# A change to a kernel

A Trainium2 kernel in Tile for eight cores. Each change is traced through the code before it is run; then its result is given, and at the end why.

## The inputs

From the reference program:

~~~python
kernel_name = 'mk_early_fusion_d1_tok_img1024_r4_9262cf'
~~~

The reference program's inputs, by name, type and shape, before any split over the cores:

~~~text
x: bfloat16 [32, 3, 96, 96]
txt: bfloat16 [32, 77, 256]
L0_tok_ln1_g: bfloat16 [768]
L0_tok_ln1_b: bfloat16 [768]
L0_tok_W_proj: bfloat16 [768, 256]
L0_tok_b_proj: bfloat16 [256]
L0_tok_ln2_g: bfloat16 [256]
L0_tok_ln2_b: bfloat16 [256]
L0_tok_cls_token: bfloat16 [1, 1, 256]
L0_tok_pos_emb: bfloat16 [1, 37, 256]
L0_attn_ln_gamma: bfloat16 [256]
L0_attn_ln_beta: bfloat16 [256]
L0_attn_w_qkv: bfloat16 [256, 3072]
L0_attn_w_out: bfloat16 [1024, 256]
L0_ffn_gate_w: bfloat16 [16, 256]
L0_ffn_gate_b: bfloat16 [16]
L0_ffn_We1: bfloat16 [16, 256, 128]
L0_ffn_be1: bfloat16 [16, 128]
L0_ffn_We2: bfloat16 [16, 128, 256]
L0_ffn_be2: bfloat16 [16, 256]
L0_ffn_We3: bfloat16 [16, 256, 128]
L0_ffn_be3: bfloat16 [16, 128]
L0_ffn_ws1: bfloat16 [256, 256]
L0_ffn_bs1: bfloat16 [256]
L0_ffn_ws2: bfloat16 [256, 256]
L0_ffn_bs2: bfloat16 [256]
L0_ffn_ws3: bfloat16 [256, 256]
L0_ffn_bs3: bfloat16 [256]
~~~

## The kernel

This version passes the check below. Lines that stand in the diff are not repeated here, as marked.

~~~python
import numpy as np
import ml_dtypes
import concourse.bass as bass
from concourse import mybir
F32 = mybir.dt.float32
BF = mybir.dt.bfloat16
ACT = mybir.ActivationFunctionType
OP = mybir.AluOpType
AX = mybir.AxisListType
NI = 4
NT = 114
D = 256
NH = 16
NE = 16
TOK = NI * NT
# ... lines 16 to 72 stand in the diff
        we1 = wp.tile([128, NE, 2, 128], BF, name="we1")
        we3 = wp.tile([128, NE, 2, 128], BF, name="we3")
        we2 = wp.tile([128, NE, D], BF, name="we2")
        ws1 = wp.tile([128, 2, D], BF, name="ws1")
        ws3 = wp.tile([128, 2, D], BF, name="ws3")
        ws2 = wp.tile([128, 2, D], BF, name="ws2")
# ... lines 79 to 117 stand in the diff
            r0 += n
# ... lines 119 to 139 stand in the diff
            SY.dma_start(out=t_[:], in_=I[k].rearrange("(t p) n -> p t n", p=128))
        for q4 in range(2):
            e0, e1 = q4 * 8, q4 * 8 + 8
            SY.dma_start(out=we1[:, e0:e1], in_=I["ffn_We1"][e0:e1].rearrange("e (t p) i -> p e t i", p=128))
            SY.dma_start(out=we3[:, e0:e1], in_=I["ffn_We3"][e0:e1].rearrange("e (t p) i -> p e t i", p=128))
# ... lines 145 to 247 stand in the diff
        G.memset(mneg[:], 0.0)
# ... lines 249 to 280 stand in the diff
                for t in range(2):
# ... lines 282 to 308 stand in the diff
            mT = wk.tile([128, TOK], BF, name="mT")
            V.tensor_copy(mT[:], pm[:].rearrange("p i t -> p (i t)"))
            scT = bank("S", [128, 4, 512], bufs=1)
            for hh in range(4):
# ... lines 313 to 322 stand in the diff
                             vb[:, im, g * 4 + hh, :], start=True, stop=True)
                rc = st.tile([NT, 4], F32, name="rc")
                V.reciprocal(rc[:], po[0:NT, :, 64])
                V.tensor_tensor(Ot[:, im, g * 4:g * 4 + 4, :], po[0:NT, :, 0:64],
                                rc[:].unsqueeze(2).to_broadcast([NT, 4, 64]), OP.mult)
                pT = bank("aux", [128, 2, NT], BF)
                for t in range(2):
                    T.transpose(pT[:, t, :],
# ... lines 331 to 336 stand in the diff
        G.memset(xlT[:, :, :, NT:], 0.0)
        lg = ap_.tile([NT, NI, 16], F32, name="lg")
        for im in range(NI):
            pa = bank("mm", [128, 256])
            for kt in range(8):
                T.matmul(pa[:], OT[:, kt, im, :], wo[:, kt, :], start=(kt == 0), stop=(kt == 7))
            V.tensor_tensor(h[:, im, :], h[:, im, :], pa[0:NT], OP.add)
            bs = st.tile([128, 6], F32, name="bs")
# ... lines 345 to 351 stand in the diff
            V.tensor_copy(xh[:, 0], xf[:])
            G.tensor_tensor(xh[:, 1], xf[:], xh[:, 0], OP.subtract)
            for w_, dst in ((0, xfT), (1, xlT)):
                pt = bank("aux", [128, 2, NT], BF)
                for t in range(2):
                    T.transpose(pt[:, t, :], xh[:, w_, t * 128:(t + 1) * 128], ident[0:NT, 0:NT])
                S.copy(dst[:, :, im, 0:NT], pt[:])
            pl = bank("aux", [128, 16])
            n = 0
            for src in (xfT, xlT):
                for t in range(2):
                    T.matmul(pl[:], src[:, t, im, :], gwT[:, t, :], start=(n == 0), stop=(n == 3))
                    n += 1
            V.tensor_copy(lg[:, im, :], pl[0:NT])
        def bc16(t_):
            return t_[:].unsqueeze(2).to_broadcast([NT, NI, 16])
        mx = st.tile([NT, NI], F32, name="mx")
        V.tensor_reduce(mx[:], lg[:], AX.X, OP.max)
        V.tensor_tensor(lg[:], lg[:], bc16(mx), OP.subtract)
        ex = ap_.tile([NT, NI, 16], F32, name="ex")
        S.activation(ex[:], lg[:], ACT.Exp)
        sm = st.tile([NT, NI], F32, name="sm")
        V.tensor_reduce(sm[:], ex[:], AX.X, OP.add)
        V.reciprocal(sm[:], sm[:])
        V.tensor_tensor(ex[:], ex[:], bc16(sm), OP.mult)
        sb = ap_.tile([NT, NI, 16], F32, name="sb")
        V.tensor_tensor(sb[:], ex[:], gb[:].unsqueeze(1).to_broadcast([NT, NI, 16]), OP.add)
        s2 = sb[:].rearrange("p i (q two) -> p (i q) two", two=2)
        psum_ = ap_.tile([NT, NI * 8], F32, name="psum_")
        pmax_ = ap_.tile([NT, NI * 8], F32, name="pmax_")
        V.tensor_tensor(psum_[:], s2[:, :, 0], s2[:, :, 1], OP.add)
        V.tensor_tensor(pmax_[:], s2[:, :, 0], s2[:, :, 1], OP.max)
        a2 = psum_[:].rearrange("p (q two) -> p q two", two=2)
        b2 = pmax_[:].rearrange("p (q two) -> p q two", two=2)
        gs = ap_.tile([NT, NI * 4], F32, name="gs")
        gt = ap_.tile([NT, NI * 4], F32, name="gt")
        V.tensor_tensor(gs[:], a2[:, :, 0], a2[:, :, 1], OP.max)
        V.tensor_tensor(gt[:], b2[:, :, 0], b2[:, :, 1], OP.add)
        V.tensor_tensor(gs[:], gs[:], gt[:], OP.max)
        g2 = gs[:].rearrange("p (q two) -> p q two", two=2)
        hi = ap_.tile([NT, NI * 2], F32, name="hi")
        lo = ap_.tile([NT, NI * 2], F32, name="lo")
        V.tensor_tensor(hi[:], g2[:, :, 0], g2[:, :, 1], OP.max)
        V.tensor_tensor(lo[:], g2[:, :, 0], g2[:, :, 1], OP.min)
        hi2 = hi[:].rearrange("p (i two) -> p i two", two=2)
        lo2 = lo[:].rearrange("p (i two) -> p i two", two=2)
        th = ap_.tile([NT, NI], F32, name="th")
        tl = ap_.tile([NT, NI], F32, name="tl")
        V.tensor_tensor(th[:], hi2[:, :, 0], hi2[:, :, 1], OP.min)
        V.tensor_tensor(tl[:], lo2[:, :, 0], lo2[:, :, 1], OP.max)
        V.tensor_tensor(th[:], th[:], tl[:], OP.max)
        drop = ap_.tile([NT, NI, 4], F32, name="drop")
        V.tensor_tensor(drop[:], gs[:].rearrange("p (i q) -> p i q", q=4),
                        th[:].unsqueeze(2).to_broadcast([NT, NI, 4]), OP.is_lt)
        V.tensor_scalar(drop[:], drop[:], -1e30, None, OP.mult)
        V.tensor_tensor(sb[:].rearrange("p i (q f) -> p (i q) f", f=4),
                        sb[:].rearrange("p i (q f) -> p (i q) f", f=4),
                        drop[:].rearrange("p i q -> p (i q)").unsqueeze(2).to_broadcast([NT, NI * 4, 4]), OP.add)
        cw = ap_.tile([NT, NI, 17], BF, name="cw")
        V.memset(cw[:], 1.0)
        cT = ap_.tile([17, PADC], BF, name="cT")
        G.memset(cT[:, TOK:], 0.0)
        pc4 = bank("aux", [17, NI, NT], BF)
        for im in range(NI):
            t8 = st.tile([NT, 8], F32, name="t8")
            V.max(t8[:], sb[:, im, :])
            V.scalar_tensor_tensor(cw[:, im, 0:16], sb[:, im, :], t8[:, 1:2], ex[:, im, :], OP.is_ge, OP.mult)
            T.transpose(pc4[:, im, :], cw[:, im, :], ident[0:NT, 0:NT])
        V.tensor_copy(cT[:, 0:TOK], pc4[:].rearrange("p i t -> p (i t)"))
        cd = nc.dram_tensor("cd", [16, TOK], BF)
        SY.dma_start(out=cd[:, :], in_=cT[0:16, 0:TOK])
        cB = ap_.tile([128, NE, TOK], BF, name="cB")
        for q4 in range(4):
            SY.dma_start(out=cB[:, q4 * 4:q4 * 4 + 4, :],
# ... lines 426 to 474 stand in the diff
~~~

## The check

Each version is built for the chip and then run in the instruction-level simulator with its race detector on. The run must end, and the outputs must be finite and agree with the reference within bounds. A version can fail by a data race, a semaphore race, a deadlock, NaN or inf, wrong values, a read of memory that it has not written, or a refusal by the build. The simulator fills memory that was never written with NaN and refuses most reads of bytes that still belong to an earlier tile. Tile gives a tile its slot at its first write; tiles of one tag take their slots in the order in which the code first writes them, while other ready work may be reordered; a deadlock over slots is found when the kernel is built. The race detector takes semaphore waits and drains, with what follows from them, as order. Queue order serves between TensorE's matmuls and transposes, except in the row-tile case below; on another engine it does not order a compute instruction's write after an earlier compute instruction's read, whatever the distance. It also counts as data races, when nothing orders them, two engines on one PSUM bank and 32-partition quadrant, reads included; two matmuls from different row tiles of one tiling mode into one bank and quadrant; and two Pool instructions in which different Q7 cores both read or both write the same 16 partitions, the cores being counted from each operand's start partition. A wait on an engine's compute instruction covers its earlier compute instructions. Most reads of SBUF or PSUM bytes last written under another tensor's name are refused, padding included.

## Change 1, to the kernel above

~~~diff
--- before.py
+++ after.py
@@ -16,57 +16,45 @@
 PADC = 472
 EPS = 1e-5
 SHARD = ("core_a", "core_b", "hbm")
-EVEN = list(range(1, 37)) + [0] + list(range(37, 114))
-ODD = list(range(37, 101)) + list(range(1, 37)) + [0] + list(range(101, 114))
-ORDER = [EVEN, ODD]
-P0 = [0, 64]
+ORDER = list(range(1, 37)) + [0] + list(range(37, 114))
+NP = 36
 def input_shard_spec():
     return {"x": (SHARD, None, None, None), "txt": (SHARD, None, None)}
-def _rope_tables():
+def _consts():
     inv = 1.0 / 10000.0 ** (np.arange(0, 64, 2, dtype=np.float64) / 64)
-    cos = np.zeros((128, TOK), np.float32)
-    sin = np.zeros((128, 2, TOK), np.float32)
-    for img in range(NI):
-        ref = np.array(ORDER[img % 2])
-        p = np.maximum(ref - 1, 0).astype(np.float64)
-        ang = inv[:, None] * p[None, :]
-        for h in range(4):
-            cos[32 * h:32 * h + 32, img * NT:(img + 1) * NT] = np.cos(ang)
-            sin[32 * h:32 * h + 32, 0, img * NT:(img + 1) * NT] = -np.sin(ang)
-            sin[32 * h:32 * h + 32, 1, img * NT:(img + 1) * NT] = np.sin(ang)
-    return np.concatenate([cos, sin.reshape(128, 2 * TOK)], axis=1).astype(ml_dtypes.bfloat16)
-def _consts():
-    ident = np.eye(128, dtype=np.float32)
-    sel = np.zeros((128, 128), np.float32)
+    p = np.maximum(np.array(ORDER) - 1, 0).astype(np.float64)
+    ang = np.tile(inv[:, None] * p[None, :], (4, 1))
+    ident = np.eye(128)
+    sel = np.zeros((128, 128))
     sel[::32, :] = 1.0
-    return np.concatenate([ident, sel], axis=1).astype(ml_dtypes.bfloat16)
+    sel2 = np.zeros((128, 128))
+    sel2[100, :] = 1.0
+    parts = [ident, sel, sel2, np.cos(ang), -np.sin(ang), np.sin(ang)]
+    return np.concatenate(parts, axis=1).astype(np.float32).astype(ml_dtypes.bfloat16)
 def kernel(tc, ins, outs):
     nc = tc.nc
     out = outs[0]
     T, V, S, G, SY = nc.tensor, nc.vector, nc.scalar, nc.gpsimd, nc.sync
     I = {k.replace("L0_", ""): v[:] for k, v in ins.items()}
-    rope_d = nc.inline_tensor(_rope_tables(), name="ropetab")
     cst_d = nc.inline_tensor(_consts(), name="csttab")
     with tc.tile_pool(name="w", bufs=1) as wp, \
             tc.tile_pool(name="a", bufs=1) as ap_, \
             tc.tile_pool(name="wk", bufs=2) as wk, \
             tc.tile_pool(name="st", bufs=4) as st, \
             tc.psum_pool(name="ps", bufs=1) as ps:
-        XW = 16 + 72 * 96 + 464
-        x_sb = wp.tile([128, XW], BF, name="x_sb")
-        xsq = wp.tile([128, 460, 2], BF, name="xsq")
-        wpj = wp.tile([128, 6, 256], BF, name="wpj")
-        gW = wp.tile([128, 6, 258], BF, name="gW")
-        g1c = wp.tile([128, 6], BF, name="g1c")
-        g1f = wp.tile([128, 6], F32, name="g1f")
-        b1c = wp.tile([128, 6], BF, name="b1c")
-        b1b = wp.tile([128, 6, 128], BF, name="b1b")
+        x_sb = wp.tile([128, 1152 + 448], BF, name="x_sb")
+        xsq = wp.tile([128, 16 * 72 + 32], BF, name="xsq")
+        wpj = wp.tile([48, 16, 256], BF, name="wpj")
+        gW = wp.tile([128, 16, 258], BF, name="gW")
+        g1c = wp.tile([48, 2, 16], BF, name="g1c")
+        g1f = wp.tile([48, 16], F32, name="g1f")
         ones = wp.tile([128, 128], BF, name="ones")
         hb = wp.tile([NT, NI, D], BF, name="hb")
-        posz = wp.tile([NT, 2, D], BF, name="posz")
-        bc = wp.tile([128, 3, D], BF, name="bc")
-        cst = wp.tile([128, 256], BF, name="cst")
-        rope = wp.tile([128, 3 * TOK], BF, name="rope")
+        posz = wp.tile([NT, D], BF, name="posz")
+        posp = wp.tile([NP, D], BF, name="posp")
+        vec = wp.tile([1, 3, D], BF, name="vec")
+        gbr = wp.tile([1, 16], BF, name="gbr")
+        cst = wp.tile([128, 384 + 3 * NT], BF, name="cst")
         wq = wp.tile([128, 2, 3072], BF, name="wq")
         wr = wp.tile([128, 2, 4, 2, 2, 128], BF, name="wr")
         wo = wp.tile([128, 8, D], BF, name="wo")
@@ -79,39 +67,37 @@
         be2 = wp.tile([17, D], BF, name="be2")
         rows = wp.tile([40, 128], BF, name="rows")
         gw = wp.tile([16, D], BF, name="gw")
-        gb = wp.tile([NT, 16], BF, name="gb")
         ident = cst[:, 0:128]
         osel = cst[:, 128:256]
-        V.memset(x_sb[:, 6912:XW], 0.0)
-        V.memset(hb[0:36, 0::2, :], 0.0)
-        V.memset(hb[64:100, 1::2, :], 0.0)
-        V.memset(posz[:], 0.0)
+        sel2 = cst[:, 256:384]
+        xs = I["x"]
+        wsrc = I["tok_W_proj"].rearrange("(p j c) e -> c p j e", j=16, c=3)
+        V.memset(hb[0:36, :, :], 0.0)
+        G.memset(posz[:], 0.0)
         V.memset(ones[:], 1.0)
         V.memset(gW[:, :, 256:258], 1.0)
-        xs = I["x"]
+        V.memset(x_sb[:, 1152:1600], 1.0)
+        SY.dma_start(out=hb[37:114, :, :], in_=I["txt"].rearrange("b t d -> t b d"))
+        S.dma_start(out=cst[:], in_=cst_d[:])
+        cls = I["tok_cls_token"].rearrange("a b d -> (a b) d")
+        G.dma_start(out=hb[36:37, :, :], in_=cls.unsqueeze(1).to_broadcast([1, NI, D]))
+        G.dma_start(out=posz[36:37, :], in_=I["tok_pos_emb"][0, 0:1])
         with nc.allow_non_contiguous_dma(reason="patch layout"):
-            for sh in range(8):
-                eng = (SY, S, G)[sh % 3]
-                eng.dma_start(
-                    out=x_sb[sh::8, 16 - 2 * sh:16 - 2 * sh + 6912].rearrange("p (n w) -> p n w", w=96),
-                    in_=xs.rearrange("b c (h p) w -> p (b c h) w", p=16))
-            SY.dma_start(out=wpj[:], in_=I["tok_W_proj"].rearrange("(p r) e -> p r e", r=6))
-            G.dma_start(out=g1c[:], in_=I["tok_ln1_g"].rearrange("(p r) -> p r", r=6))
-            G.dma_start(out=b1c[:], in_=I["tok_ln1_b"].rearrange("(p r) -> p r", r=6))
-            txt = I["txt"]
-            te = txt.rearrange("(b two) t d -> two t b d", two=2)
-            SY.dma_start(out=hb[37:114, 0::2, :], in_=te[0])
-            S.dma_start(out=hb[0:64, 1::2, :], in_=te[1, 0:64])
-            S.dma_start(out=hb[101:114, 1::2, :], in_=te[1, 64:77])
-            cls = I["tok_cls_token"].rearrange("a b d -> (a b) d")
-            for par, sl in ((0, 36), (1, 100)):
-                for im in (0, 1):
-                    G.dma_start(out=hb[sl:sl + 1, par + 2 * im, :], in_=cls)
-                G.dma_start(out=posz[sl:sl + 1, par, :], in_=I["tok_pos_emb"][0, 0:1])
-                G.dma_start(out=posz[P0[par]:P0[par] + 36, par, :], in_=I["tok_pos_emb"][0, 1:37])
-            for i, k in enumerate(("tok_b_proj", "tok_ln2_g", "tok_ln2_b")):
-                G.dma_start(out=bc[:, i, :], in_=I[k].unsqueeze(0).to_broadcast([128, D]))
-        S.dma_start(out=cst[:], in_=cst_d[:])
+            for c in range(3):
+                SY.dma_start(out=wpj[c * 16:c * 16 + 16], in_=wsrc[c])
+            for c in range(3):
+                G.dma_start(out=g1c[c * 16:c * 16 + 16, 0, :],
+                            in_=I["tok_ln1_g"].rearrange("(p j c) -> c p j", j=16, c=3)[c])
+            for pr in range(2):
+                for b in range(2):
+                    for c in range(3):
+                        p = pr * 64 + c * 16
+                        (S if pr else SY).dma_start(
+                            out=x_sb[p:p + 16, b * 576:(b + 1) * 576].rearrange("p (h w) -> p h w", w=96),
+                            in_=xs[2 * pr + b, c].rearrange("(h p) w -> p h w", p=16))
+            for c in range(3):
+                G.dma_start(out=g1c[c * 16:c * 16 + 16, 1, :],
+                            in_=I["tok_ln1_b"].rearrange("(p j c) -> c p j", j=16, c=3)[c])
         r0 = 0
         for k, n in (("attn_ln_gamma", 2), ("attn_ln_beta", 2), ("ffn_bs1", 2), ("ffn_bs3", 2)):
             G.dma_start(out=rows[r0:r0 + n], in_=I[k].rearrange("(a b) -> a b", a=n))
@@ -119,21 +105,18 @@
         for k in ("ffn_be1", "ffn_be3"):
             G.dma_start(out=rows[r0:r0 + 16], in_=I[k])
             r0 += 16
+        for i, k in enumerate(("tok_b_proj", "tok_ln2_g", "tok_ln2_b")):
+            G.dma_start(out=vec[:, i, :], in_=I[k].unsqueeze(0))
+        G.dma_start(out=posp[:], in_=I["tok_pos_emb"][0, 1:37])
         qsrc = I["attn_w_qkv"].rearrange("(t p) n -> p t n", p=128)
-        for g in range(4):
+        for g in range(2):
             for o in (0, 1024):
-                SY.dma_start(out=wq[:, :, o + g * 256:o + (g + 1) * 256],
-                             in_=qsrc[:, :, o + g * 256:o + (g + 1) * 256])
-                for t in range(2):
-                    G.tensor_copy(wr[:, o // 1024, g, t].rearrange("p a (h d) -> p a h d", h=4),
-                                  wq[:, t, o + g * 256:o + (g + 1) * 256].rearrange(
-                                      "p (h a d) -> p a h d", h=4, a=2))
-            if g == 0:
-                SY.dma_start(out=rope[:], in_=rope_d[:])
-                SY.dma_start(out=wq[:, :, 2048:3072], in_=qsrc[:, :, 2048:3072])
+                SY.dma_start(out=wq[:, :, o + g * 512:o + (g + 1) * 512],
+                             in_=qsrc[:, :, o + g * 512:o + (g + 1) * 512])
+        SY.dma_start(out=wq[:, :, 2048:3072], in_=qsrc[:, :, 2048:3072])
         SY.dma_start(out=wo[:], in_=I["attn_w_out"].rearrange("(t p) n -> p t n", p=128))
         G.dma_start(out=gw[:], in_=I["ffn_gate_w"])
-        G.dma_start(out=gb[:], in_=I["ffn_gate_b"].unsqueeze(0).to_broadcast([NT, 16]))
+        G.dma_start(out=gbr[:], in_=I["ffn_gate_b"].unsqueeze(0))
         G.dma_start(out=be2[0:16], in_=I["ffn_be2"])
         G.dma_start(out=be2[16:17], in_=I["ffn_bs2"].unsqueeze(0))
         for t_, k in ((ws1, "ffn_ws1"), (ws3, "ffn_ws3"), (ws2, "ffn_ws2")):
@@ -145,103 +128,126 @@
             SY.dma_start(out=we2[:, e0:e1], in_=I["ffn_We2"][e0:e1].rearrange("e p d -> p e d"))
         def bank(tag, shape, dt=F32, bufs=2):
             return ps.tile(shape, dt, name=tag, tag=tag, bufs=bufs)
-        def rstd_of(var, scale, eps, rows_, nm):
-            ebias = epsb[0:rows_, eps]
+        mhalf = wp.tile([128, 1], F32, name="mhalf")
+        V.memset(mhalf[:], -0.5)
+        def rstd_of(var, scale, eps, n, nm):
             r = st.tile([128, 1], F32, name="rs_" + nm, tag="rs_" + nm)
-            S.activation(r[0:rows_], var, ACT.Ln, bias=ebias, scale=scale)
-            S.activation(r[0:rows_], r[0:rows_], ACT.Exp, scale=-0.5)
+            V.tensor_scalar(r[0:n], var, scale, eps, OP.mult, OP.add)
+            G.tensor_tensor(r[0:n], r[0:n], mhalf[0:n], OP.pow)
             return r
-        epst = wp.tile([128, 2], F32, name="epst")
-        V.memset(epst[:, 0:1], EPS)
-        V.memset(epst[:, 1:2], EPS * EPS)
-        class _E:
-            def __getitem__(self, k):
-                return epst[k[0], k[1]:k[1] + 1]
-        epsb = _E()
+        def stats(src, n, scale, eps, nm):
+            bs = st.tile([128, 6], F32, name="bs_" + nm)
+            V.bn_stats(bs[0:n], src)
+            mv = st.tile([128, 2], F32, name="mv_" + nm)
+            V.bn_aggr(mv[0:n], bs[0:n])
+            return mv, rstd_of(mv[0:n, 1:2], scale, eps, n, nm)
+        h = ap_.tile([NT, NI, D], F32, name="h")
+        for im in range(NI):
+            G.tensor_tensor(h[:, im, :], hb[:, im, :], posz[:], OP.add)
         pc = bank("aux", [128, 40], BF)
         T.transpose(pc[:], rows[:], ident[0:40, 0:40])
         cols = wp.tile([128, 40], F32, name="cols")
         V.tensor_copy(cols[:], pc[:])
-        pg = bank("aux", [128, 2, 16], BF)
-        for t in range(2):
-            T.transpose(pg[:, t, :], gw[:, t * 128:(t + 1) * 128], ident[0:16, 0:16])
-        gwT = wp.tile([128, 2, 16], BF, name="gwT")
-        V.tensor_copy(gwT[:], pg[:])
-        h = ap_.tile([NT, NI, D], F32, name="h")
-        for par in range(2):
-            p0 = P0[par]
-            G.tensor_tensor(posz[p0:p0 + 36, par, :], posz[p0:p0 + 36, par, :], bc[p0:p0 + 36, 2, :], OP.add)
+        xT = ap_.tile([128, 2, NI, 128], BF, name="xT")
+        G.memset(xT[:, :, :, NT:], 0.0)
+        def attn_in(im, n, lo):
+            mv, r = stats(h[0:n, im, :], n, 1.0 + EPS, EPS * EPS, "a")
+            xn = wk.tile([NT, D], BF, name="xn")
+            V.tensor_scalar(xn[0:n], h[0:n, im, :], mv[0:n, 0:1], r[0:n], OP.subtract, OP.mult)
+            pt = bank("aux", [128, 2, 128], BF)
+            for t in range(2):
+                T.transpose(pt[:, t, 0:n], xn[0:n, t * 128:(t + 1) * 128], ident[0:n, 0:n])
+            for t in range(2):
+                S.activation(xT[:, t, im, lo:n], pt[:, t, lo:n], ACT.Identity,
+                             bias=cols[:, 2 + t:3 + t], scale=cols[:, t:t + 1])
         for im in range(NI):
-            G.tensor_tensor(h[:, im, :], hb[:, im, :], posz[:, im % 2, :], OP.add)
-        V.tensor_copy(g1f[:], g1c[:])
-        for j in range(6):
-            V.tensor_scalar(gW[:, j, 0:256], wpj[:, j, :], g1f[:, j:j + 1], None, OP.mult)
-        G.tensor_copy(b1b[:], b1c[:].unsqueeze(2).to_broadcast([128, 6, 128]))
-        S.activation(xsq[:], x_sb[:, 16:16 + 7360].rearrange("p (n q) -> p n q", q=16)[:, :, 0:2], ACT.Square)
-        def xpatch(im, r):
-            o = 16 + (im * 3 + r % 3) * 576 + r // 3
-            return x_sb[:, o:o + 1009:16]
-        def sqpatch(im, r):
-            o = (im * 3 + r % 3) * 36
-            return xsq[:, o:o + 64, r // 3]
-        pG = bank("aux", [128, 2, 256])
-        for j in range(6):
-            T.matmul(pG[:, 0, :], ones[:, :], gW[:, j, 0:256], start=(j == 0), stop=(j == 5))
-        for j in range(6):
-            T.matmul(pG[:, 1, :], b1b[:, j, :], wpj[:, j, :], start=(j == 0), stop=(j == 5))
+            attn_in(im, NT, NP)
+        V.tensor_copy(g1f[:], g1c[:, 0, :])
+        for j in range(16):
+            if j % 8 < 5:
+                V.tensor_scalar(gW[0:48, j, 0:256], wpj[:, j, :], g1f[:, j:j + 1], None, OP.mult)
+            else:
+                S.activation(gW[0:48, j, 0:256], wpj[:, j, :], ACT.Copy, scale=g1f[:, j:j + 1])
+            if j % 8 == 7:
+                V.tensor_copy(gW[64:112, j - 7:j + 1, 0:256], gW[0:48, j - 7:j + 1, 0:256])
+        for pr in range(2):
+            p = pr * 64
+            src = x_sb[p:p + 48, 0:1152].rearrange("p (n q) -> p q n", q=16)
+            dst = xsq[p:p + 48, 0:1152].rearrange("p (q n) -> p q n", q=16)
+            if pr:
+                V.tensor_tensor(dst, src, src, OP.mult)
+            else:
+                S.activation(dst, src, ACT.Square)
+            V.memset(xsq[p:p + 48, 1152:], 0.0)
+        pB = bank("aux", [1, 256])
+        for j in range(16):
+            T.matmul(pB[:], g1c[:, 1, j:j + 1], wpj[:, j, :], start=(j == 0), stop=(j == 15))
+        bwh = wp.tile([1, 2, 256], BF, name="bwh")
+        V.tensor_copy(bwh[:, 0], pB[:])
+        V.tensor_tensor(bwh[:, 1], pB[:], bwh[:, 0], OP.subtract)
+        accs = [bank("mm", [128, 257]) for _ in range(2)]
+        for j in range(16):
+            for pr in range(2):
+                for b in range(2):
+                    o = b * 576 + j
+                    T.matmul(accs[pr][64 * b:64 * b + 64, :], x_sb[64 * pr:64 * pr + 48, o:o + 1009:16],
+                             gW[64 * pr:64 * pr + 48, j, 0:257], start=(j == 0), stop=(j == 15))
+        sqs = [bank("aux", [128, 1]) for _ in range(2)]
+        for j in range(16):
+            for pr in range(2):
+                for b in range(2):
+                    o = j * 72 + b * 36
+                    T.matmul(sqs[pr][64 * b:64 * b + 64, :], xsq[64 * pr:64 * pr + 48, o:o + 64],
+                             ones[64 * pr:64 * pr + 48, 0:1], start=(j == 0), stop=(j == 15))
+        g1h = wp.tile([128, 2, 256], BF, name="g1h")
+        V.tensor_copy(g1h[96:128, 0], accs[0][96:128, 0:256])
+        V.tensor_tensor(g1h[96:128, 1], accs[0][96:128, 0:256], g1h[96:128, 0], OP.subtract)
         G1B = wp.tile([128, 256], F32, name="G1B")
         bWB = wp.tile([128, 256], F32, name="bWB")
-        S.copy(G1B[:], pG[:, 0, :])
-        V.tensor_tensor(bWB[:], pG[:, 1, :], bc[:, 0, :], OP.add)
+        g2B = wp.tile([128, 256], F32, name="g2B")
+        posb = wp.tile([NP, 256], F32, name="posb")
+        pbw = bank("S", [128, 4, 512], bufs=1)
+        T.matmul(pbw[:, 0, 0:256], ones[0:1, :], bwh[:, 0], start=True, stop=False)
+        T.matmul(pbw[:, 0, 0:256], ones[0:1, :], bwh[:, 1], start=False, stop=False)
+        T.matmul(pbw[:, 0, 0:256], ones[0:1, :], vec[:, 0], start=False, stop=True)
+        T.matmul(pbw[:, 1, 0:256], ones[0:1, :], vec[:, 1], start=True, stop=True)
+        T.matmul(pbw[0:NP, 2, 0:256], ones[0:1, 0:NP], vec[:, 2], start=True, stop=True)
+        S.copy(bWB[:], pbw[:, 0, 0:256])
+        S.copy(g2B[:], pbw[:, 1, 0:256])
+        V.tensor_tensor(posb[:], pbw[0:NP, 2, 0:256], posp[:], OP.add)
+        for w_ in range(2):
+            T.matmul(pbw[:, 3, 0:256], sel2[96:128, :], g1h[96:128, w_], start=(w_ == 0), stop=(w_ == 1))
+        S.copy(G1B[:], pbw[:, 3, 0:256])
         for pr in range(2):
-            acc = bank("mm", [128, 257])
-            for j in range(6):
-                for par in range(2):
-                    T.matmul(acc[64 * par:64 * par + 64, :], xpatch(2 * pr + par, j), gW[:, j, 0:257],
-                             start=(j == 0), stop=(j == 5))
-            sq = bank("aux", [128, 1])
-            for j in range(6):
-                for par in range(2):
-                    T.matmul(sq[64 * par:64 * par + 64, :], sqpatch(2 * pr + par, j), ones[:, 0:1],
-                             start=(j == 0), stop=(j == 5))
+            acc, sq = accs[pr], sqs[pr]
             nmu = st.tile([128, 1], F32, name="nmu")
             V.tensor_scalar(nmu[:], acc[:, 256:257], -1.0 / 768, None, OP.mult)
             mu2 = st.tile([128, 1], F32, name="mu2")
             V.tensor_tensor(mu2[:], nmu[:], nmu[:], OP.mult)
             var = st.tile([128, 1], F32, name="var")
             V.scalar_tensor_tensor(var[:], sq[:], 1.0 / 768, mu2[:], OP.mult, OP.subtract)
-            V.tensor_scalar(var[:], var[:], 0.0, None, OP.max)
-            r1 = rstd_of(var[:], 1.0, 0, 128, "t1")
+            V.tensor_scalar(var[:], var[:], 0.0, EPS, OP.max, OP.add)
+            r1 = st.tile([128, 1], F32, name="r1")
+            G.tensor_tensor(r1[:], var[:], mhalf[:], OP.pow)
             z = wk.tile([128, 256], F32, name="z")
             V.scalar_tensor_tensor(z[:], G1B[:], nmu[:], acc[:, 0:256], OP.mult, OP.add)
             V.scalar_tensor_tensor(z[:], z[:], r1[:], bWB[:], OP.mult, OP.add)
-            bs = st.tile([128, 6], F32, name="bs")
-            V.bn_stats(bs[:], z[:])
-            mv = st.tile([128, 2], F32, name="mv")
-            V.bn_aggr(mv[:], bs[:])
-            r2 = rstd_of(mv[:, 1:2], 1.0, 0, 128, "t2")
+            mv, r2 = stats(z[:], 128, 1.0, EPS, "t")
             V.tensor_scalar(z[:], z[:], mv[:, 0:1], r2[:], OP.subtract, OP.mult)
-            V.tensor_tensor(z[:], z[:], bc[:, 1, :], OP.mult)
-            for par in range(2):
-                p0 = P0[par]
-                hs = h[p0:p0 + 36, 2 * pr + par, :]
-                V.tensor_tensor(hs, hs, z[p0:p0 + 36, :], OP.add)
-        xT = ap_.tile([128, 2, NI, 128], BF, name="xT")
-        G.memset(xT[:, :, :, NT:], 0.0)
-        for im in range(NI):
-            bs = st.tile([128, 6], F32, name="bs")
-            V.bn_stats(bs[0:NT], h[:, im, :])
-            mv = st.tile([128, 2], F32, name="mv")
-            V.bn_aggr(mv[0:NT], bs[0:NT])
-            r = rstd_of(mv[0:NT, 1:2], 1.0 + EPS, 1, NT, "a")
-            xn = wk.tile([NT, D], BF, name="xn")
-            V.tensor_scalar(xn[:], h[:, im, :], mv[0:NT, 0:1], r[0:NT], OP.subtract, OP.mult)
-            pt = bank("aux", [128, 2, NT], BF)
-            for t in range(2):
-                T.transpose(pt[:, t, :], xn[:, t * 128:(t + 1) * 128], ident[0:NT, 0:NT])
-            for t in range(2):
-                S.activation(xT[:, t, im, 0:NT], pt[:, t, :], ACT.Identity,
-                             bias=cols[:, 2 + t:3 + t], scale=cols[:, t:t + 1])
+            V.tensor_tensor(z[:], z[:], g2B[:], OP.mult)
+            zs = wk.tile([NP, 256], F32, name="zs")
+            S.copy(zs[:], z[64:64 + NP, :])
+            V.tensor_tensor(h[0:NP, 2 * pr, :], z[0:NP, :], posb[:], OP.add)
+            V.tensor_tensor(h[0:NP, 2 * pr + 1, :], zs[:], posb[:], OP.add)
+        pg = bank("aux", [128, 2, 16], BF)
+        for t in range(2):
+            T.transpose(pg[:, t, :], gw[:, t * 128:(t + 1) * 128], ident[0:16, 0:16])
+        gwT = wp.tile([128, 2, 16], BF, name="gwT")
+        V.tensor_copy(gwT[:], pg[:])
+        pgb = bank("aux", [NT, 16])
+        T.matmul(pgb[:], ones[0:1, 0:NT], gbr[:], start=True, stop=True)
+        gb = wp.tile([NT, 16], F32, name="gb")
+        V.tensor_copy(gb[:], pgb[:])
         vb = ap_.tile([NT, NI, NH, 65], BF, name="vb")
         G.memset(vb[:, :, :, 64:65], 1.0)
         mneg = ap_.tile([NT, NI, 128], BF, name="mneg")
@@ -249,32 +255,50 @@
         Ot = ap_.tile([NT, NI, NH, 64], BF, name="Ot")
         OT = ap_.tile([128, 8, NI, 128], BF, name="OT")
         G.memset(OT[:, :, :, NT:], 0.0)
-        cosb = rope[:, 0:TOK].unsqueeze(1).to_broadcast([128, 2, TOK])
-        sinb = rope[:, TOK:].rearrange("p (a t) -> p a t", a=2)
+        cosb = cst[:, 384:384 + NT]
+        sinb = cst[:, 384 + NT:384 + 3 * NT].rearrange("p (a t) -> p a t", a=2)
+        def rope(X, R, lo, hi, pool):
+            n = hi - lo
+            Rv = R[:, :, 0:TOK].rearrange("p a (i t) -> p a i t", t=NT)[:, :, :, lo:hi]
+            cb = cosb[:, lo:hi].unsqueeze(1).unsqueeze(1).to_broadcast([128, 2, NI, n])
+            sb_ = sinb[:, :, lo:hi].unsqueeze(2).to_broadcast([128, 2, NI, n])
+            t2 = wk.tile([128, 2, NI, n], BF, name="t2_%d" % lo)
+            (G if pool else V).tensor_tensor(t2[:], X[:, ::-1], sb_, OP.mult)
+            t1 = wk.tile([128, 2, NI, n], BF, name="t1_%d" % lo)
+            V.tensor_tensor(t1[:], X[:], cb, OP.mult)
+            V.tensor_tensor(Rv, t1[:], t2[:], OP.add)
         def padded(nm, shape, n):
             ts = [ap_.tile(shape, BF, name="%s%d" % (nm, i)) for i in range(n)]
             for t_ in ts:
                 G.memset(t_[:, :, TOK:], 0.0)
             return ts
-        RQ = padded("RQ", [128, 2, PADC], 2)
-        RK = padded("RK", [128, 2, PADC], 2)
+        RQ = padded("RQ", [128, 2, PADC], 4)
+        RK = padded("RK", [128, 2, PADC], 4)
         PTs = padded("PT", [NT, 4, PADC], 2)
-        hcs = [t_[:, 0, :] for t_ in padded("hc", [128, 1, PADC], 4)]
-        def project(g, o):
-            X = wk.tile([128, 2, TOK], BF, name="X")
+        hcs = [t_[:, 0, :] for t_ in padded("hc", [128, 1, 480], 4)]
+        for o in range(2):
+            for g in range(4):
+                for t in range(2):
+                    G.tensor_copy(wr[:, o, g, t].rearrange("p a (h d) -> p a h d", h=4),
+                                  wq[:, t, o * 1024 + g * 256:o * 1024 + (g + 1) * 256].rearrange(
+                                      "p (h a d) -> p a h d", h=4, a=2))
+        def proj_text(g, o):
+            n = NT - NP
+            X = wk.tile([128, 2, NI, n], BF, name="Xt")
             for ab in range(2):
-                pq = bank("mm", [128, TOK])
-                for t in range(2):
-                    T.matmul(pq[:], wr[:, o // 1024, g, t, ab, :], xT[:, t, :, 0:NT], start=(t == 0), stop=(t == 1))
-                S.copy(X[:, ab, :], pq[:])
-            R = RQ[g % 2] if o == 0 else RK[g % 2]
-            t2 = wk.tile([128, 2, TOK], BF, name="t2")
+                pq = bank("mm", [128, NI, n])
+                for t in range(2):
+                    T.matmul(pq[:], wr[:, o, g, t, ab, :], xT[:, t, :, NP:NT], start=(t == 0), stop=(t == 1))
+                S.copy(X[:, ab], pq[:])
+            rope(X, (RQ, RK)[o][g], NP, NT, True)
+        def proj_patch(g, o):
+            X = wk.tile([128, 2, NI, NP], BF, name="Xp")
+            pq = bank("mm", [128, 2, NI, NP])
             for ab in range(2):
-                G.tensor_tensor(t2[:, ab, :], X[:, 1 - ab, :], sinb[:, ab, :], OP.mult)
-            t1 = wk.tile([128, 2, TOK], BF, name="t1")
-            V.tensor_tensor(t1[:], X[:], cosb, OP.mult)
-            V.tensor_tensor(R[:, :, 0:TOK], t1[:], t2[:], OP.add)
-            return R
+                for t in range(2):
+                    T.matmul(pq[:, ab], wr[:, o, g, t, ab, :], xT[:, t, :, 0:NP], start=(t == 0), stop=(t == 1))
+            S.copy(X[:], pq[:])
+            rope(X, (RQ, RK)[o][g], 0, NP, True)
         def vproj(im):
             for hf in range(2):
                 pv = bank("mm", [128, 512])
@@ -282,27 +306,23 @@
                     T.matmul(pv[:], xT[:, t, im, :],
                              wq[:, t, 2048 + hf * 512:2048 + (hf + 1) * 512], start=(t == 0), stop=(t == 1))
                 S.copy(vb[:, im, hf * 8:hf * 8 + 8, 0:64], pv[0:NT].rearrange("p (h d) -> p h d", d=64))
-        for g in range(4):
-            Q = project(g, 0)
-            K = project(g, 1024)
-            if g == 0:
-                for im in range(NI):
-                    vproj(im)
-            def scores(dst, stat, mov, first):
-                for im in range(NI):
-                    for ab in range(2):
-                        for hh in range(4):
-                            pr = slice(32 * hh, 32 * hh + 32)
-                            T.matmul(dst[:, hh, im * NT:(im + 1) * NT],
-                                     stat[pr, ab, im * NT:im * NT + 128],
-                                     mov[pr, ab, im * NT:(im + 1) * NT],
-                                     start=(first and im == 0 and ab == 0), stop=(ab == 1),
-                                     skip_group_check=True)
+        def scores(dst, stat, mov, first):
+            for im in range(NI):
+                for ab in range(2):
+                    for hh in range(4):
+                        pr = slice(32 * hh, 32 * hh + 32)
+                        T.matmul(dst[:, hh, im * NT:(im + 1) * NT],
+                                 stat[pr, ab, im * NT:im * NT + 128],
+                                 mov[pr, ab, im * NT:(im + 1) * NT],
+                                 start=(first and im == 0 and ab == 0), stop=(ab == 1),
+                                 skip_group_check=True)
+        def att_a(g):
             sc = bank("S", [128, 4, 512], bufs=1)
-            scores(sc, Q, K, True)
+            scores(sc, RQ[g], RK[g], True)
             V.tensor_reduce(
                 mneg[:].rearrange("p i (h c) -> p h i c", c=32)[:, :, :, 0],
                 sc[0:NT, :, 0:TOK].rearrange("p h (i t) -> p h i t", t=NT), AX.X, OP.max, negate=True)
+        def att_b(g):
             pm = bank("aux", [128, NI, NT], BF)
             for im in range(NI):
                 T.transpose(pm[:, im, :], mneg[:, im, :], ident[0:NT, 0:NT])
@@ -313,10 +333,11 @@
                 pr = slice(32 * hh, 32 * hh + 32)
                 T.matmul(scT[:, hh, 0:TOK], osel[pr, :], mT[pr, :], start=True, stop=False,
                          skip_group_check=True)
-            scores(scT, K, Q, False)
+            scores(scT, RK[g], RQ[g], False)
+            S.activation(PTs[g % 2][:, :, 0:TOK], scT[0:NT, :, 0:TOK], ACT.Exp, scale=0.125)
+        def att_d(g, ims):
             PT = PTs[g % 2]
-            S.activation(PT[:, :, 0:TOK], scT[0:NT, :, 0:TOK], ACT.Exp, scale=0.125)
-            for im in range(NI):
+            for im in ims:
                 po = bank("mm", [128, 4, 65])
                 for hh in range(4):
                     T.matmul(po[:, hh, :], PT[:, hh, im * NT:im * NT + 128],
@@ -331,6 +352,24 @@
                                 Ot[:, im, g * 4 + 2 * t:g * 4 + 2 * t + 2, :].rearrange("p h d -> p (h d)"),
                                 ident[0:NT, 0:NT])
                 S.copy(OT[:, 2 * g:2 * g + 2, im, 0:NT], pT[:])
+        for g in range(4):
+            for o in range(2):
+                proj_text(g, o)
+        for im in range(NI):
+            attn_in(im, NP, 0)
+        for o in range(2):
+            proj_patch(0, o)
+        att_a(0)
+        for im in range(NI):
+            vproj(im)
+        att_b(0)
+        for g in range(1, 4):
+            for o in range(2):
+                proj_patch(g, o)
+            att_a(g)
+            att_d(g - 1, range(NI))
+            att_b(g)
+        att_d(3, range(NI))
         xfT = ap_.tile([128, 2, NI, 128], BF, name="xfT")
         xlT = ap_.tile([128, 2, NI, 128], BF, name="xlT")
         G.memset(xfT[:, :, :, NT:], 0.0)
@@ -345,7 +384,7 @@
             V.bn_stats(bs[0:NT], h[:, im, :])
             mv = st.tile([128, 2], F32, name="mv")
             V.bn_aggr(mv[0:NT], bs[0:NT])
-            r = rstd_of(mv[0:NT, 1:2], 1.0, 0, NT, "f")
+            r = rstd_of(mv[0:NT, 1:2], 1.0, EPS, NT, "f")
             xf = wk.tile([NT, D], F32, name="xf")
             V.tensor_scalar(xf[:], h[:, im, :], mv[0:NT, 0:1], r[0:NT], OP.subtract, OP.mult)
             xh = wk.tile([NT, 2, D], BF, name="xh")
@@ -426,49 +465,51 @@
                          in_=cd[:][q4 * 4:q4 * 4 + 4, :].unsqueeze(0).to_broadcast([128, 4, TOK]))
         y = bank("S", [128, 4, 512], bufs=1)
         units = [(None, i) for i in range(2)] + [(e, 0) for e in range(NE)]
-        for n, (e, i) in enumerate(units):
-            p1 = bank("mm", [128, TOK])
-            p3 = bank("aux", [128, TOK])
-            for t in range(2):
-                w1 = ws1[:, t, i * 128:(i + 1) * 128] if e is None else we1[:, e, t, :]
-                T.matmul(p1[:], w1, xfT[:, t, :, 0:NT], start=(t == 0), stop=(t == 1))
-            for t in range(2):
-                w3 = ws3[:, t, i * 128:(i + 1) * 128] if e is None else we3[:, e, t, :]
-                T.matmul(p3[:], w3, xfT[:, t, :, 0:NT], start=(t == 0), stop=(t == 1))
-            bb1 = cols[:, 4 + i:5 + i] if e is None else cols[:, 8 + e:9 + e]
-            bb3 = cols[:, 6 + i:7 + i] if e is None else cols[:, 24 + e:25 + e]
-            s1 = wk.tile([128, TOK], BF, name="s1")
-            S.activation(s1[:], p1[:], ACT.Silu, bias=bb1)
-            hc = hcs[n % 4]
-            if e is None:
-                V.scalar_tensor_tensor(hc[:, 0:TOK], p3[:], bb3, s1[:], OP.add, OP.mult)
-                w2 = ws2[:, i, :]
-            else:
-                u = wk.tile([128, TOK], BF, name="u")
-                V.scalar_tensor_tensor(u[:], p3[:], bb3, s1[:], OP.add, OP.mult)
-                V.tensor_tensor(hc[:, 0:TOK], u[:], cB[:, e, :], OP.mult)
-                w2 = we2[:, e, :]
-            for im in range(NI):
-                T.matmul(y[:, im, 0:256], hc[:, im * NT:im * NT + 128], w2, start=(n == 0), stop=(n == 17))
-            if n == 1:
-                for im in range(NI):
-                    T.matmul(y[:, im, 0:256], cT[:, im * NT:im * NT + 128], be2[:], start=False, stop=False)
-        mine = ap_.tile([128, NI, D], BF, name="mine")
-        V.memset(mine[96:128], 0.0)
-        for im in range(NI):
-            V.tensor_tensor(mine[0:NT, im, :], h[:, im, :], y[0:NT, im, 0:256], OP.add)
-        every = ap_.tile([128, 8, NI * D], BF, name="every")
-        with tc.collective(replica_groups=[list(range(8))], shared_outs=[every[:]], sems=1) as cc:
-            (recv,) = cc.sems
-            cc.remote_dma_broadcast_einops(every[:], mine[:].rearrange("p i d -> p (i d)"),
-                                           remote_sem=recv, repeat="R p f -> S p R f")
-            cc.wait_inc(recv, 16, acquire=[every[:]])
-        ev = every[:].rearrange("p r (b two d) -> p two (r b) d", two=2, d=D)
-        ov = out.rearrange("(rb two) t d -> two t rb d", two=2)
-        SY.dma_start(out=ov[0, 1:37], in_=ev[0:36, 0])
-        S.dma_start(out=ov[0, 0:1], in_=ev[36:37, 0])
-        SY.dma_start(out=ov[0, 37:114], in_=ev[37:114, 0])
-        S.dma_start(out=ov[1, 37:101], in_=ev[0:64, 1])
-        SY.dma_start(out=ov[1, 1:37], in_=ev[64:100, 1])
-        S.dma_start(out=ov[1, 0:1], in_=ev[100:101, 1])
-        S.dma_start(out=ov[1, 101:114], in_=ev[101:114, 1])
+        HT = 2 * NT
+        for hv in range(2):
+            ims = (2 * hv, 2 * hv + 1)
+            for n, (e, i) in enumerate(units):
+                p1 = bank("mm", [128, 2, NT])
+                p3 = bank("aux", [128, 2, NT])
+                for t in range(2):
+                    w1 = ws1[:, t, i * 128:(i + 1) * 128] if e is None else we1[:, e, t, :]
+                    T.matmul(p1[:], w1, xfT[:, t, 2 * hv:2 * hv + 2, 0:NT], start=(t == 0), stop=(t == 1))
+                for t in range(2):
+                    w3 = ws3[:, t, i * 128:(i + 1) * 128] if e is None else we3[:, e, t, :]
+                    T.matmul(p3[:], w3, xfT[:, t, 2 * hv:2 * hv + 2, 0:NT], start=(t == 0), stop=(t == 1))
+                bb1 = cols[:, 4 + i:5 + i] if e is None else cols[:, 8 + e:9 + e]
+                bb3 = cols[:, 6 + i:7 + i] if e is None else cols[:, 24 + e:25 + e]
+                p1f = p1[:].rearrange("p i t -> p (i t)")
+                p3f = p3[:].rearrange("p i t -> p (i t)")
+                s1 = wk.tile([128, HT], BF, name="s1")
+                S.activation(s1[:], p1f, ACT.Silu, bias=bb1)
+                hc = hcs[n % 4]
+                if e is None:
+                    V.scalar_tensor_tensor(hc[:, 0:HT], p3f, bb3, s1[:], OP.add, OP.mult)
+                    w2 = ws2[:, i, :]
+                else:
+                    u = wk.tile([128, HT], BF, name="u")
+                    V.scalar_tensor_tensor(u[:], p3f, bb3, s1[:], OP.add, OP.mult)
+                    V.tensor_tensor(hc[:, 0:HT], u[:], cB[:, e, hv * HT:(hv + 1) * HT], OP.mult)
+                    w2 = we2[:, e, :]
+                for q, im in enumerate(ims):
+                    T.matmul(y[:, im, 0:256], hc[:, q * NT:q * NT + 128], w2, start=(n == 0), stop=(n == 17))
+                if n == 1:
+                    for im in ims:
+                        T.matmul(y[:, im, 0:256], cT[:, im * NT:im * NT + 128], be2[:], start=False, stop=False)
+            mine = ap_.tile([128, 2, D], BF, name="mine%d" % hv)
+            G.memset(mine[96:128], 0.0)
+            for q, im in enumerate(ims):
+                V.tensor_tensor(mine[0:NT, q, :], h[:, im, :], y[0:NT, im, 0:256], OP.add)
+            every = ap_.tile([128, 8, 2 * D], BF, name="every%d" % hv)
+            with tc.collective(replica_groups=[list(range(8))], shared_outs=[every[:]], sems=1) as cc:
+                (recv,) = cc.sems
+                cc.remote_dma_broadcast_einops(every[:], mine[:].rearrange("p i d -> p (i d)"),
+                                               remote_sem=recv, repeat="R p f -> S p R f")
+                cc.wait_inc(recv, 16, acquire=[every[:]])
+            ev = every[:].rearrange("p r (b d) -> p r b d", b=2)
+            ov = out.rearrange("(r four) t d -> four t r d", four=4)
+            for q, im in enumerate(ims):
+                SY.dma_start(out=ov[im, 1:37], in_=ev[0:36, :, q])
+                S.dma_start(out=ov[im, 0:1], in_=ev[36:37, :, q])
+                SY.dma_start(out=ov[im, 37:114], in_=ev[37:114, :, q])
~~~

### Trace

1. Hunks in order.
 - Hunk 1: one `ORDER` for all images. Rope tables and `sel2` are folded into `cst`. `x_sb` is re-laid as 48 partitions per image pair. New `posp`, `vec`, `gbr`; `wpj`, `gW`, `g1c` become 16-column tiles.
 - Hunk 2: the loads for that layout; `x_sb[:, 1152:1600]` set to 1.0.
 - Hunk 3: `wq` loaded in halves, `gbr` instead of `gb`, `vec`, `posp`.
 - Hunk 4: `rstd_of` by `OP.pow` on Pool, `stats`, `attn_in`, a new patch projection with `accs` (tag `mm`), `sqs` (tag `aux`) and `pbw` (tag `S`).
 - Hunks 5 to 8: `rope`, `proj_text`, `proj_patch`, `att_a/b/d`; four `RQ`, four `RK`; `hcs` of 480 columns.
 - Hunk 9: bias index 0 becomes `EPS`.
 - Hunk 10: the expert loop runs twice (`hv`), with `HT = 228`, two `mine`, two `every`, two collectives.

2. Patch layout. Old index: `row*48 + sh*6 + r`, with column `2*sh + r//3` and channel `r%3`. That is `(p j c)` with c fastest, as `wsrc` splits it. `x_sb[p:p+16, ...]` holds partition c*16+row, columns h*96+w, so patch n, pixel column j is at n*16+j. Operand `o:o+1009:16` takes 64 columns. At b=0, j=0 they are 0..1008; at b=1, j=15 they are 591..1599, inside 1600. Columns 1152 on are ones. Partitions 0:48 and 64:112 are fully loaded, and no other partitions are read. This closes.

3. Does partition 100 of `accs[0]` really hold the sum of `gW`? Partition 100 is b=1, patch index 36, column 576+j+576 = 1152+j, which is 1.0. The sum over 48 partitions and 16 j is therefore the full column sum. `sel2[100, :] = 1.0` broadcasts it; rows 96:100 are finite and weighted by zero. The hi/lo split in `g1h` has one PSUM input per instruction. Correct.

4. Squares: `xsq` columns j*72+n. Operand end at j=15, b=1 is 1080+36+64 = 1180 ≤ 1184, and 1152 on is memset to 0 by `V.memset(xsq[p:p+48, 1152:], 0.0)`. Unused rows have positive variance because of `0.0, EPS, OP.max, OP.add`. No NaN arises there.

5. Row tiles and banks. `accs[0]` takes only row tile 0, `accs[1]` only row tile 64; `b` chooses column tile 0 or 64. `sqs` likewise. In `pbw`, banks 0 to 2 come from rows 0, bank 3 from row 96. No two row tiles meet in one bank. The start flag at b=1 clears quadrants 2 and 3 only, as the Trainium skill's PSUM page has it (bank × quadrants written). Tags: mm 2 + aux 2 + S 4 = 8 banks. Between `accs`/`sqs` and their last readers only `pbw` is taken, so no slot cycle.

6. First `attn_in(im, NT, NP)`: rows 0:36 of `h` are 0 from `hb` and `posz`, giving variance 0 and (1e-10)^-0.5 = 1e5, times 0: finite. Row 36 is the class token and lies in columns 36:114, written in this pass. The second pass writes 0:36 after the patch add, which Tile orders by dependency on `h`. Together they cover 0:114; the memset covers 114:128. Pool's `OP.pow` works on SBUF only, as that engine needs. The Trainium skill does not say whether `pow` is accepted there.

7. Attention: `RQ[g]` columns 0:456 come from two `rope` calls (36:114 and 0:36 of each image), 456:472 from `padded`. The last stationary slice is 342:470. `pq` of `proj_patch` is 288 fp32, one bank, and the first half is complete before the second `start`. `PTs[g % 2]` is consumed by `att_d(g - 1, ...)` before being rewritten two groups on. Closed.

8. Space, in bytes per partition, each tile rounded to 32.
 - Pool `w`: 88480, with `wq` 12288, `gW` 8256, and `we1`, `we2`, `we3`, `wpj`, `wr` 8192 each.
 - Pool `a`: 97952, with `every` 2×8192, `cB` 14592, `RQ`+`RK` 15104, `vb` 8320, `Ot`+`OT` 16384.
 - Pool `wk`: 2×11968 = 23936.
 - Pool `st`: 17 tags × 4 × 32 = 2176.
 Total 212544. The limit of about 208 KiB is about 212,800, so about 300 bytes remain. It fits by this count, though a small builder reservation could undo it; that remains a risk of refusal.

9. Expert loop, who writes `hc`? `padded("hc", [128, 1, 480], 4)` runs `G.memset(t_[:, :, TOK:], 0.0)`, that is columns 456:480. The loop writes `hc[:, 0:HT]`, columns 0:228, in every unit: either `V.scalar_tensor_tensor(hc[:, 0:HT], ...)` or `V.tensor_tensor(hc[:, 0:HT], u[:], ...)`. Both `hv` trips write the same 0:228.

10. What is read? `T.matmul(y[:, im, 0:256], hc[:, q * NT:q * NT + 128], w2, ...)`. At q=0: columns 0:128, written. At q=1: columns 114:242. Columns 228:242 lie after the written range and before 456. Could another write cover them? In the old loop 0:456 was written, so the pad at `TOK` joined it directly; now nothing writes 228:456 of any `hc`. First trip hv=0, n=0, `hcs[0]`, im=1: fourteen columns per partition never written. Middle trip n=9, `hcs[1]`: the same. Last trip hv=1, n=17, im=3: the same.

11. Is it harmless because the columns feed output partitions 114:128, which `y[0:NT, ...]` leaves out? For the final values, yes: `mine[0:NT]` takes rows 0:114 only. But the matmul itself reads the bytes, and the check fails a read of memory that was not written. Those bytes hold the NaN fill. Each `hc` has its own name in a one-buffer pool, so the bytes have no earlier legitimate writer under that name.

12. The rest of hunk 10. `cT[:, im*NT:im*NT+128]` still has its pad from 456. `y` uses bank `im`, so hv=0's reads of banks 0 and 1 do not share a bank with hv=1's writes. `mine%d` rows 96:128 are memset, then 96:114 overwritten. `ov` uses index r*4+im, matching four images per core and the single `ORDER`: 0:36 to tokens 1:37, 36 to 0, 37:114 unchanged. No further fault.

13. Weighing. The gap in `hc` at columns 228:242 is met on every schedule, at the first shared-expert matmul for image 1. The tight space total is only a possible earlier refusal. The read of unwritten memory should be the first failure; the same bytes would otherwise appear as NaN on the way. The forecast is a failure by a read of never-written columns of `hc`.

Verdict before the run: it reads memory that it has not written, or goes out of bounds (chance of passing: 5 in 100).

### Result

The version read memory that it had not written, or went out of bounds.

~~~text
concourse.bass_interp.WorkerFailure: Worker process crashed during simulation: 1 (exit code 1), 2 (exit code 1), 3 (exit code 1), 4 (exit code 1), 5 (exit code 1), 6 (exit code 1), 7 (exit code 1), 8 (exit code 1)
Worker 1 raised RuntimeError: Attempt to read data for sbuf tensor hc0_542 (id: 91) accessed memory that's partially uninitialized
(The other workers' errors are in this exception's `raised`, and on stderr.)
~~~

## Trying a fix

Steps 9 to 11 found this fault: `hc0` in the message is `hcs[0]`, whose columns 228:242 are read by the image 1 matmul but never written. All four `hc` tiles share it; one `G.memset` per tile over columns 228:456 supplies the bytes for both trips.

~~~diff
--- before.py
+++ after.py
@@ -277,4 +277,6 @@
         PTs = padded("PT", [NT, 4, PADC], 2)
         hcs = [t_[:, 0, :] for t_ in padded("hc", [128, 1, 480], 4)]
+        for t_ in hcs:
+            G.memset(t_[:, 2 * NT:TOK], 0.0)
         for o in range(2):
             for g in range(4):
~~~

Each `hc` is now written at 0:228 by the loop and 228:480 by memsets, so the largest read, 114:242, is covered. No tile grows, so the space total stays. The first fault stopped the run before the two collectives, so a later one may show, such as a Pool core conflict from `G.memset(mine[96:128], 0.0)`, which starts at partition 96. A pass is more likely than not. Chance of passing: 74 in 100.

The patched version passed the check.

The run confirms that filling columns 228:456 of the four `hc` tiles removes the fault; the patched version was not run on a chip. The `mine` and collective risks in the forecast did not show. The patch cures the unwritten read and keeps the two-trip loop. It gives up four Pool memsets that fill more than needed: the widest slice ends at 242, so 14 of their 228 columns are read. No other printed place needs mending.

## Why change 1 failed

The rule that decides is the check's refusal of a read of bytes that nothing has written, whether or not the result is used. By the code, those stationary columns feed output rows 114 to 127 of `y`, which are discarded. The TensorE page of the Trainium skill gives a matmul as `lhsT.T @ rhs`, so each stationary column feeds only its own output row, and stale bytes would spoil only those rows. By the code, then, the patch does not change the kept rows of `y`; it gives defined values to bytes that the matmul reads and whose results are dropped. Before the change the loop wrote 0 to 455 and the pad at `TOK` met it.

The trace in hindsight. The forecast was right; steps 9 to 11 decided it. Step 8 holds on recount of the printed tiles: "`wk`: 2×11968 = 23936". Per buffer, padded to 32, `xn` 512, `z` 1024, `zs` 1024, `t2_36`, `t1_36` and `Xt` 1248 each, `t2_0`, `t1_0` and `Xp` 576 each, `mT` 928, `xf` 1024, `xh` 1024, `s1` 480 and `u` 480 sum to 11968. Its "17 tags" holds too (`bs_a`, `mv_a`, `rs_a`, `bs_t`, `mv_t`, `rs_t`, `nmu`, `mu2`, `var`, `r1`, `rc`, `bs`, `mv`, `rs_f`, `mx`, `sm`, `t8` make 17).

The first result already settled the space and `pow` doubts, since the build finished. The pass of the patched version bears out step 12: no further fault showed in the rest of hunk 10.

To carry over. When a loop is split so that a reused buffer is filled to a shorter length, recompute where its padding must begin, and compare the widest slice read (start plus 128) with the columns actually written.
